# A change to a kernel

A Trainium2 kernel in raw Bass. Each change is traced through the code before it is run; then its result is given, and at the end why.

## The inputs

From the reference program:

~~~python
kernel_name = 'mk_macaron_d1_jaxref_r4_5ff95c'
~~~

The reference program's inputs, by name, type and shape:

~~~text
L0_attn_x: float32 [4, 2048, 256]
L0_attn_W_q: float32 [256, 256]
L0_attn_W_k: float32 [256, 256]
L0_attn_W_v: float32 [256, 256]
L0_attn_W_g: float32 [256, 256]
L0_attn_W_o: float32 [256, 256]
L0_attn_log_decay: float32 [256]
L0_ffn_norm_g: float32 [256]
L0_ffn_norm_b: float32 [256]
L0_ffn_slot_g: float32 [256]
L0_ffn_slot_b: float32 [256]
L0_ffn_scale: float32 [1]
L0_ffn_slot_embeds: float32 [16, 64, 256]
L0_ffn_Wg: float32 [16, 256, 512]
L0_ffn_bg: float32 [16, 512]
L0_ffn_Wu: float32 [16, 256, 512]
L0_ffn_bu: float32 [16, 512]
L0_ffn_Wd: float32 [16, 512, 256]
L0_ffn_bd: float32 [16, 256]
~~~

## The kernel

This version passes the check below. Parts that the changes do not touch are left out, as marked.

~~~python
import math
from collections import namedtuple
from contextlib import ExitStack
import concourse.bass as bass
from concourse import mybir
F32 = mybir.dt.float32
F32R = mybir.dt.float32r
ALU = mybir.AluOpType
ACT = mybir.ActivationFunctionType
AX_X = mybir.AxisListType.X
P = 128
B, T, D = 4, 2048, 256
E, S, F = 16, 64, 512
CHUNK = 32
EPS = 1e-5
KD = D // P
KF = F // P
SL = E * S
NSC = SL // P
GT = 4
GN = GT * P
NG = T // GN
BANK = 512
HB = SL // BANK
DMA = 16
AT_SLOTS = 34624
AT_ROW_MAX = AT_SLOTS + 4 * KD * SL * B
AT_LOGITS = AT_ROW_MAX + 4 * B * NG * GT
AT_EXP = AT_LOGITS + 4 * NG * NSC * GN
AT_PARTS = AT_EXP + 4 * NSC * GN + 28672
AT_SMALL = AT_PARTS + 32768
LOGITS_GROUP = 4 * NSC * GN
class Scope:
# ... lines 34 to 36 left out
    def sb(self, name, shape, dt=F32):
        return self.ctx.enter_context(self.nc.sbuf_tensor(self.tag + name, shape, dt))
    def ps(self, name, shape):
        return self.ctx.enter_context(self.nc.psum_tensor(self.tag + name, shape, F32))
    def sem(self, name):
        self.named[name] = self.nc.alloc_semaphore(self.tag + name)
        self.sems.append(self.named[name])
        return self.named[name]
# ... lines 45 to 48 left out
class Stage:
    def __init__(self, al, tag):
        self.al, self.tag, self.named = al, tag, {}
    def sb(self, name, shape, offset, dt=F32):
        return self.al.nc.alloc_sbuf_tensor_at(self.al.tag + self.tag + name, shape, dt, offset=offset)
    def row(self, offset, *tensors):
        made = []
        for name, shape, dt in tensors:
            made.append(self.sb(name, shape, offset, dt))
            offset += -(-4 * math.prod(shape[1:]) // 32) * 32
        return made
    def sem(self, name):
        self.named[name] = self.al.sem(self.tag + name)
        return self.named[name]
# ... lines 63 to 69 left out
def pool_wait(pool, c, sem, value, col=0):
    pool.wait_ge(sem, value)
    pool.tensor_tensor(c["pool_carrier"][:, col:col + 1], c["minus_half"][:, 0:1], c["minus_half"][:, 0:1], ALU.add)
def token_places(al, tag):
    st = Stage(al, tag)
    place = AT_EXP + 4 * NSC * GN
    xin = st.row(place, *((f"xin{i}", [P, GT, D], F32) for i in range(2)))
    xT_hi = st.row(place + 12288, *((f"xT_hi{i}", [P, KD, GN], F32R) for i in range(2)))
    xT_lo = st.row(place + 20480, *((f"xT_lo{i}", [P, KD, GN], F32R) for i in range(2)))
    stats0, stats1, mv0, mv1, var_eps0, var_eps1, rstd0, rstd1 = st.row(
# ... lines 80 to 82 left out
def first_tokens(al, c, tag, tk, x_in, banks):
    x_g = x_in.rearrange("b (g p t) d -> (b g) p t d", g=NG, t=GT)
    loaded = [al.sem(f"{tag}loaded{i}") for i in range(2)]
    stats_done, mv_done, var_done, rstd_done, xn_done, tr_done, hi_done, lo_done = (
        al.sem(tag + n) for n in ("stats_done", "mv_done", "var_done", "rstd_done", "xn_done", "tr_done", "hi_done", "lo_done"))
    def load(sp, i):
        sp.dma_start(tk.xin[i][:, :, :], x_g[i]).then_inc(loaded[i], DMA)
    def all_loaded(sp):
        for s in loaded:
            sp.wait_ge(s, DMA)
    def statistics(dve):
        dve.wait_ge(loaded[0], DMA)
        for t in range(GT):
            dve.bn_stats(tk.stats[0][:, t, :], tk.xin[0][:, t, :]).then_inc(stats_done, 1)
        dve_wait(dve, c, stats_done, GT)
        for t in range(GT):
            dve.bn_aggr(tk.mv[0][:, t, :], tk.stats[0][:, t, :]).then_inc(mv_done, 1)
    def scale(pool):
        pool_wait(pool, c, mv_done, GT)
        pool.tensor_scalar(tk.var_eps[0][:, :], tk.mv[0][:, :, 1], 1.0 + EPS, EPS * EPS, ALU.mult, ALU.add).then_inc(var_done, 1)
        pool.wait_ge(var_done, 1)
        pool.tensor_tensor(tk.rstd[0][:, :], tk.var_eps[0][:, :], c["minus_half"][:, 0:GT], ALU.pow).then_inc(rstd_done, 1)
    def normalize(dve):
        dve.wait_ge(rstd_done, 1)
        dve.wait_ge(mv_done, GT)
        for t in range(GT):
            dve.tensor_scalar(tk.xin[0][:, t, :], tk.xin[0][:, t, :], tk.mv[0][:, t, 0:1], tk.rstd[0][:, t:t + 1],
                              ALU.subtract, ALU.mult).then_inc(xn_done, 1)
    def transpose(pe):
        pe.wait_ge(xn_done, GT)
        for k in range(KD):
            for t in range(GT):
                mm = pe.transpose(banks[k][:, t * P:(t + 1) * P], tk.xin[0][:, t, k * P:(k + 1) * P], c["ident"][:, :])
            mm.then_inc(tr_done, 1)
    def hi(act):
        for k in range(KD):
            act.wait_ge(tr_done, k + 1)
            act.activation(tk.xT_hi[0][:, k, :], banks[k][:, :], ACT.Copy).then_inc(hi_done, 1)
    def lo(dve, k):
# ... lines 122 to 128 stand in the diff
        columns, both = al.sb("columns", [P, 2, KD]), al.sb("both", [P, 2, KD])
        gains, offsets, scaled_gain = al.sb("gains", [P, KD]), al.sb("offsets", [P, KD]), al.sb("scaled_gain", [P, KD])
        shift_all = al.sb("shift_all", [P, 1])
        plain, weights = al.sb("plain", [P, KD, SL]), al.sb("weights", [P, KD, SL])
        bias_rows = al.sb("bias_rows", [E * KF, 2, P])
        stats, mv = al.sb("stats", [P, NSC, 6]), al.sb("mv", [P, NSC, 2])
        var_eps, rstd = al.sb("var_eps", [P, NSC]), al.sb("rstd", [P, NSC])
        banks = [al.ps(f"bank{i}", [P, BANK]) for i in range(8)]
        tr, tokens_tr, small = banks[0:KD * HB], banks[KD * HB:KD * HB + KD], banks[KD * HB + KD]
        ps_shift = banks[KD * HB + KD + 1]
# ... lines 139 to 141 left out
        stats_done, mv_done, var_done, rstd_done = (al.sem(n) for n in ("stats_done", "mv_done", "var_done", "rstd_done"))
        emb_done, shift_mm, all_out, shift_done = (al.sem(n) for n in ("emb_done", "shift_mm", "all_out", "shift_done"))
# ... lines 144 to 149 stand in the diff
        block = ctx.enter_context(nc.Block())
        def half_of(n):
            h, k = units[n]
            return k, slice(h * BANK, (h + 1) * BANK)
        @block.sync
        def _(sp):
# ... lines 156 to 161 stand in the diff
                             (c["shift"][:, :], "norm_b")):
                sp.dma_start(place.unsqueeze(2), prm[v].rearrange("(k p a) -> p k a", p=P, a=1),
                             allow_slow_non_contiguous=True).then_inc(columns_loaded, DMA)
# ... lines 165 to 171 stand in the diff
            pool.memset(c["ones"][:, :], 1.0).then_inc(const_done, 1)
            pool.memset(c["minus_half"][:, :], -0.5).then_inc(const_done, 1)
            pool.memset(c["ident"][:, :], 0.0).then_inc(ident_zero, 1)
# ... lines 175 to 180 stand in the diff
            pool.wait_ge(const_done, 3)
            pool.tensor_tensor(rstd[:, :], var_eps[:, :], c["minus_half"][:, 0:NSC], ALU.pow).then_inc(rstd_done, 1)
            tokens.scale(pool)
            pool.wait_ge(columns_loaded, 5 * DMA)
            pool.tensor_scalar(scaled_gain[:, :], c["gain"][:, :], scale[:, 0:1], 0.0, ALU.mult, ALU.add).then_inc(gain_step, 1)
            pool.wait_ge(gain_step, 1)
            pool.tensor_tensor(gains[:, :], scaled_gain[:, :], columns[:, 0, :], ALU.mult).then_inc(gain_step, 1)
# ... lines 188 to 193 stand in the diff
                k, half = half_of(n)
                dve.wait_ge(plain_done, n + 1)
                dve.tensor_scalar(weights[:, k, half], plain[:, k, half], gains[:, k:k + 1], offsets[:, k:k + 1],
                                  ALU.mult, ALU.add).then_inc(weights_done, 1)
# ... lines 198 to 202 left out
            for t in range(NSC):
                if t % PER == 0:
                    dve.wait_ge(emb_loaded[t // PER], DMA)
                dve.bn_stats(stats[:, t, :], emb[:, t, :]).then_inc(stats_done, 1)
# ... lines 207 to 213 stand in the diff
                dve.tensor_scalar(emb[:, t, :], emb[:, t, :], mv[:, t, 0:1], rstd[:, t:t + 1],
                                  ALU.subtract, ALU.mult).then_inc(emb_done, 1)
            tokens.normalize(dve)
# ... lines 217 to 224 left out
            dve.tensor_scalar(shift_all[:, :], ps_shift[:, NSC:NSC + 1], 1.0, None, ALU.mult).then_inc(all_out, 1)
            dve.wait_ge(all_out, 1)
            dve.tensor_scalar(c["slot_shift"][:, :], ps_shift[:, 0:NSC], shift_all[:, 0:1], scale[:, 0:1],
                              ALU.add, ALU.mult).then_inc(shift_done, 1)
        @block.tensor
        def _(pe):
            pe.wait_ge(const_done, 3)
            for n, (h, k) in enumerate(units):
                pe.wait_ge(emb_done, (h + 1) * NSC // HB)
                for j in range(BANK // P):
                    mm = pe.transpose(tr[n][:, j * P:(j + 1) * P], emb[:, h * (BANK // P) + j, k * P:(k + 1) * P],
                                      c["ident"][:, :])
# ... lines 237 to 244 left out
            for sc in range(NSC + 1):
                if sc % (NSC // HB) == 0 and sc < NSC:
                    pe.wait_ge(plain_done, KD * (sc // (NSC // HB) + 1))
                for k in range(KD):
                    mm = pe.matmul(ps_shift[:, sc:sc + 1], plain[:, k, sc * P:(sc + 1) * P] if sc < NSC else c["ones"][:, :],
                                   both[:, 1 if sc == NSC else 0, k:k + 1], start=k == 0, stop=k == KD - 1)
# ... lines 251 to 256 stand in the diff
                act.activation(plain[:, k, half], tr[n][:, :], ACT.Copy).then_inc(plain_done, 1)
            for n in range(KD * HB):
# ... lines 259 to 264 left out
def route_stage(c, al, tk, banks, experts, x_in, x_stored, slots, neg_row_max, logits_dram, xn_dram, inv_dram):
# ... lines 266 to 268 left out
    xin, xT_hi, xT_lo, stats, mv, var_eps, rstd = tk
# ... lines 270 to 280 left out
    minus_mean, offset = (minus_mean0, minus_mean1), (offset0, offset1)
    xT = al.sb("xT", [P, KD, GN], AT_SMALL + 2048)
# ... lines 283 to 287 left out
    stats_done, mv_done, var_done, rstd_done = (al.sem(n) for n in ("stats_done", "mv_done", "var_done", "rstd_done"))
# ... lines 289 to 451 left out
    def dve_program(dve):
# ... lines 453 to 499 left out
        def normalize(i):
            dve.wait_ge(rstd_done, i + 1)
            dve.wait_ge(mv_done, GT * (i + 1))
            for t in range(GT):
                last = dve.tensor_scalar(xin[i][:, t, :], xin[i][:, t, :], mv[i][:, t, 0:1],
                                         rstd[i][:, t:t + 1], ALU.subtract, ALU.mult)
            last.then_inc(xn_done, 1)
# ... lines 507 to 599 left out
    def act_program(act):
# ... lines 601 to 605 left out
        def normalize(b, g, par, tiles=range(GT)):
            if exists(b, g, 2) and act_normalizes(b, g):
                for t in tiles:
                    if t == 0:
                        act.wait_ge(offset_done, by_act(b, g))
                    last = act.activation(xin[par][:, t, :], xin[par][:, t, :], ACT.Identity, bias=offset[par][:, t:t + 1],
                                          scale=rstd[par][:, t:t + 1])
                if t == GT - 1:
                    last.then_inc(xn_by_act, 1)
        def logits_out(b, g, i, sc, drain):
# ... lines 616 to 619 left out
            act.activation(lt[:, g, sc, :], ps_l[sc % 2][:, :], ACT.Identity,
                           bias=c["slot_shift"][:, sc:sc + 1]).then_inc(logit_out, 1)
# ... lines 622 to 745 left out
        def transpose_exp(j, g, t, fill, halves=range(HB)):
# ... lines 747 to 863 left out
def expert_stage(nc, c, al, banks, route, combine, prm, slots, eout, neg_row_max, max_rows_dram):
# ... lines 865 to 871 left out
    raw = {n: (raw0[i], raw1[i]) for i, n in enumerate("gud")}
# ... lines 873 to 884 left out
        al.sem(n) for n in ("max_hi_done", "max_lo_done", "max_tr", "max_out", "max_stored"))
# ... lines 886 to 899 left out
    def load_weights(sp, e, q):
# ... lines 901 to 987 left out
    def act_program(act):
# ... lines 989 to 995 left out
        def emit(pair, first, last):
            for q in range(2):
# ... lines 998 to 1000 left out
                for f in range(KF):
# ... lines 1002 to 1004 left out
                    act.activation(gel[q][:, f, :], ps_h[f][:, 0:R], ACT.Gelu,
                                   bias=c["biases"][:, bass.ds(e * KF + f, 1)]).then_inc(gelu_done, 1)
# ... lines 1007 to 1109 left out
def combine_stage(nc, c, al, banks, experts, x_in, x_out, logits_dram, max_rows_dram, eout, stored, following):
# ... lines 1111 to 1125 left out
    xin0, xin1, xout0, xout1 = al.row(AT_LOGITS + 2 * LOGITS_GROUP, *((n, [P, GT, D], F32) for n in ("xin0", "xin1", "xout0", "xout1")))
    xin, xout = (xin0, xin1), (xout0, xout1)
    eo = al.sb("eo", [P, 2, NSC, W], AT_SLOTS, F32R)
    max_rows = [al.sb("max_rows0", [P, GN], first_place + 16384, F32R), al.sb("max_rows1", [P, GN], AT_EXP + 16384, F32R)]
    ones = al.sb("ones", [P, P], first_place + 18432, F32R)
# ... lines 1131 to 1135 left out
    last_store_waits = stored is None
    if last_store_waits:
        stored = [al.sem(f"stored{i}") for i in range(2)]
    att = following(banks[5:7]) if following else None
# ... lines 1140 to 1155 left out
    def ahead_of(b):
        return att is not None and isinstance(b, int) and b == B - 1
# ... lines 1158 to 1166 left out
    def make_ones(pool):
        pool.memset(rd(ones[:, :]), 1.0).then_inc(ones_done, 1)
    def shift(dve, n, par, sc):
# ... lines 1170 to 1173 left out
        dve.tensor_tensor(lt[par][:, sc, :], lt[par][:, sc, :], ps_r[par][:, :], ALU.add).then_inc(shifted, 1)
    def first_shifts(dve, begin, end):
        for sc in range(begin, end):
            shift(dve, 0, 0, sc)
    def spread_max(pe, n, par, first):
# ... lines 1179 to 1181 left out
        pe.matmul(ps_r[par][:, :], ones[0:2, :], max_rows[par][0:2, :], start=True, stop=True).then_inc(max_mm, 1)
# ... lines 1183 to 1186 left out
    def sp_program(sp):
        x_g = x_in.rearrange("b (g p t) d -> (b g) p t d", g=NG, t=GT)
        y_g = x_out.rearrange("b (g p t) d -> (b g) p t d", g=NG, t=GT)
        def load_x(n, par):
            sp.dma_start(xin[par][:, :, :], x_g[n]).then_inc(x_loaded[par], DMA)
        def store(n, par):
            sp.wait_ge(finished, GT * (n + 1))
            sp.dma_start(y_g[n], xout[par][:, :, :]).then_inc(stored[par], DMA)
# ... lines 1195 to 1203 left out
        def emit(b):
            for g in range(NG):
                i = b * NG + g
                if known(b, g) >= 1:
# ... lines 1208 to 1215 stand in the diff
                    for h in range(2):
                        sp.wait_ge(lo_by_pool, len(BY_POOL) * i + (h + 1) * len(BY_POOL) // 2)
                        sp.sem_inc(half_read, 1)
# ... lines 1219 to 1224 stand in the diff
                    att.load_weights(sp, "vgo")
                    att.load_tokens(sp, 1)
        batches(sp, emit)
        store(LAST, 1)
        if att is not None:
            att.all_loaded(sp)
        if last_store_waits:
            for s in stored:
                sp.wait_ge(s, B * NG // 2 * DMA)
    def pool_program(pool):
# ... lines 1235 to 1238 left out
        def first_slot_out(sc):
            pool_wait(pool, c, experts["eout_done"], 1 + 2 * B * (sc + 1))
            pool.tensor_scalar(eo[:, 0, sc, 0:D], eout[:, 0, sc, :], 1.0, 0.0, ALU.mult, ALU.add).then_inc(eo_hi_first, 1)
# ... lines 1242 to 1250 left out
        for sc in range(NSC - 1):
            first_slot_out(sc)
        pool.wait_ge(experts["hidden_mm"], KF * (E - 1))
        def emit(b):
            for g in range(NG):
                i = b * NG + g
                for m, sc in enumerate(BY_POOL):
                    lo_part(i, g % 2, sc)
                    if known(b, g) == 0 and m == 1:
                        first_slot_out(NSC - 1)
# ... lines 1261 to 1272 stand in the diff
            dve.wait_ge(hi_done, NSC * n + sc + 1)
            dve.tensor_tensor(e_lo[:, sc, :], ps_e[BY_DVE.index(sc) % 2][:, :], rd(e_hi[:, sc, :]),
                              ALU.subtract).then_inc(lo_by_dve, 1)
        def finish(n, par, t, first):
            dve.wait_ge(mixed, GT * n + t + 1)
            dve.reciprocal(half_inv[t][:, :], ps_y[t][:, D:D + 1]).then_inc(inv_done, 1)
            if t == 0:
                dve.wait_ge(x_loaded[par], DMA * (n // 2 + 1))
                if not first:
                    dve.wait_ge(stored[par], DMA * (n // 2))
            dve.wait_ge(inv_done, GT * n + t + 1)
            dve.scalar_tensor_tensor(out=xout[par][:, t, :], in0=ps_y[t][:, 0:D], scalar=half_inv[t][:, :],
                                     in1=xin[par][:, t, :], op0=ALU.mult, op1=ALU.add).then_inc(finished, 1)
        for sc in range(NSC):
# ... lines 1287 to 1290 left out
        def emit(b):
            for g in range(NG):
                i = b * NG + g
                n = known(b, g)
                for sc in range(NSC):
# ... lines 1296 to 1301 left out
                    if sc >= NSC - 2:
                        for t in range(1) if sc == NSC - 2 else range(1, GT):
                            finish(i, g % 2, t, n < 2)
# ... lines 1305 to 1316 stand in the diff
        batches(dve, emit)
    def act_program(act):
        def slot_out_hi(b, par, sc):
            act.activation(eo[:, par, sc, 0:D], eout[:, b, sc, :], ACT.Copy).then_inc(eo_hi_done, 1)
        def exponential(n, par, sc, first):
            act.wait_ge(shifted, NSC * n + sc + 1)
            if sc in BY_DVE:
# ... lines 1324 to 1328 left out
                act.activation(ps_e[k % 2][:, :], lt[par][:, sc, :], ACT.Exp).then_inc(exp_done, 1)
            else:
                act.activation(lt[par][:, sc, :], lt[par][:, sc, :], ACT.Exp).then_inc(exp_done, 1)
# ... lines 1332 to 1344 left out
        def emit(b):
            for g in range(NG):
                i = b * NG + g
                for sc in range(NSC):
# ... lines 1349 to 1352 left out
                    if exists(b, 0, NG) and sc == TAIL - 1:
                        if g == 0 and known(b, g) > 0:
                            act.wait_ge(mixed, NT * b)
# ... lines 1356 to 1367 stand in the diff
                    for k in range(KD):
                        att.tokens_hi(act, k)
# ... lines 1370 to 1430 left out
def attention_places(al, tag):
    st = Stage(al, tag)
    after_outputs = AT_SLOTS + 2 * 4 * GT * D
    free = AT_EXP + 40960
    xout = st.row(AT_SLOTS, *((f"xout{i}", [P, GT, D], F32) for i in range(2)))
    base0, base1, xT_hi1, xT_lo1, xT1, qT, v, gate0, sc = st.row(
        after_outputs, ("base0", [P, GT, D], F32), ("base1", [P, GT, D], F32), ("xT_hi1", [P, KD, GN], F32R),
        ("xT_lo1", [P, KD, GN], F32R), ("xT1", [P, KD, GN], F32), ("qT", [P, KD, GN], F32), ("v", [P, GT, D], F32),
        ("gate0", [P, KD, GN], F32), ("sc", [P, GT, P], F32))
    raw = st.row(AT_LOGITS, *((f"raw_{n}", [P, KD, D], F32) for n in "qkvgo"))
    xin1, xT_lo0, gate1, o, o_hi, o_lo, xn1 = st.row(
        AT_LOGITS + 10240, ("xin1", [P, GT, D], F32), ("xT_lo0", [P, KD, GN], F32R), ("gate1", [P, KD, GN], F32),
# ... lines 1443 to 1508 stand in the diff
        dve.bn_stats(pl.stats[:, t, :], pl.xin[0][:, t, :]).then_inc(stats_done, 1)
        if t == GT - 1:
            dve_wait(dve, c, stats_done, GT)
            for t in range(GT):
                dve.bn_aggr(pl.mv[0][:, t, :], pl.stats[:, t, :]).then_inc(mv_done, 1)
    def scale(pool):
        pool_wait(pool, c, mv_done, GT)
        pool.tensor_scalar(pl.var_eps[:, :], pl.mv[0][:, :, 1], 1.0, EPS, ALU.mult, ALU.add).then_inc(var_done, 1)
        pool.wait_ge(var_done, 1)
        pool.tensor_tensor(pl.rstd[0][:, :], pl.var_eps[:, :], c["minus_half"][:, 0:GT], ALU.pow).then_inc(rstd_done, 1)
        pool.tensor_scalar(pl.minus_mean[:, :], pl.mv[0][:, :, 0], -1.0, 0.0, ALU.mult, ALU.add).then_inc(minus_done, 1)
        pool.wait_ge(rstd_done, 1)
        pool.wait_ge(minus_done, 1)
        pool.tensor_tensor(pl.offset[:, :], pl.minus_mean[:, :], pl.rstd[0][:, :], ALU.mult).then_inc(offset_done, 1)
    def normalize(act, t):
        if t == 0:
            act.wait_ge(offset_done, 1)
        act.activation(pl.xn[0][:, t, :], pl.xin[0][:, t, :], ACT.Identity, bias=pl.offset[:, t:t + 1],
                       scale=pl.rstd[0][:, t:t + 1]).then_inc(xn_done, 1)
    def weights(pe, n):
        if n == 0:
            pe.wait_ge(w_loaded, 5 * DMA)
        if n >= 2:
            pe.wait_ge(w_lo_done, 2 * (n - 1))
# ... lines 1533 to 1541 left out
        mm.then_inc(w_tr, 1)
    def weights_hi(act, n):
        act.wait_ge(w_tr, n + 1)
        for m in range(2):
            w, k = jobs[2 * n + m]
            act.activation(pl.w_hi[w][:, k, :], banks[n % 2][:, m * D:(m + 1) * D], ACT.Copy).then_inc(w_hi_done, 1)
    def weights_lo(dve, n):
        dve.wait_ge(w_hi_done, 2 * (n + 1))
        for m in range(2):
            w, k = jobs[2 * n + m]
            dve.tensor_tensor(pl.w_lo[w][:, k, :], banks[n % 2][:, m * D:(m + 1) * D], rd(pl.w_hi[w][:, k, :]),
                              ALU.subtract).then_inc(w_lo_done, 1)
    def transpose(pe, k):
        pe.wait_ge(xn_done, GT)
        pe.wait_ge(w_lo_done, 6 + 2 * k)
        for t in range(GT):
            mm = pe.transpose(banks[k][:, t * P:(t + 1) * P], pl.xn[0][:, t, k * P:(k + 1) * P], c["ident"][:, :])
        mm.then_inc(xT_tr, 1)
    def tokens_hi(act, k):
        act.wait_ge(xT_tr, k + 1)
        act.activation(pl.xT[0][:, k, :], banks[k][:, :], ACT.Copy).then_inc(xT_out, 1)
        act.wait_ge(xT_out, k + 1)
        act.activation(pl.xT_hi[0][:, k, :], pl.xT[0][:, k, :], ACT.Copy).then_inc(xT_hi_done, 1)
# ... lines 1565 to 1571 stand in the diff
    with ExitStack() as ctx:
        al = Scope(nc, ctx, tag)
        w_hi, w_lo, mask, xin, xn, base, xout = pl.w_hi, pl.w_lo, pl.mask, pl.xin, pl.xn, pl.base, pl.xout
        xT_hi, xT_lo, xT, qT, v, gate, sc = pl.xT_hi, pl.xT_lo, pl.xT, pl.qT, pl.v, pl.gate, pl.sc
        o, o_hi, o_lo, stats, mv, var_eps, rstd = pl.o, pl.o_hi, pl.o_lo, pl.stats, pl.mv, pl.var_eps, pl.rstd
# ... lines 1577 to 1579 left out
        names = ("stats_done", "mv_done", "var_done", "rstd_done", "xn_done", "base_done", "xT_tr", "xT_hi_done",
# ... lines 1581 to 1596 left out
        def _(sp):
# ... lines 1598 to 1601 left out
            def emit(g, q, before, ahead):
                if ahead == 2:
                    sp.wait_ge(base_done, g + 1)
                    sp.dma_start(xin[q][:, :, :], x_g[g + 2]).then_inc(x_loaded[q], DMA)
# ... lines 1606 to 1609 left out
                if before:
                    sp.wait_ge(y_done, KD * g)
                    sp.dma_start(y_g[g - 1], xout[1 - q][:, :, :]).then_inc(stored[1 - q], DMA)
            groups(sp, emit)
            sp.wait_ge(y_done, KD * NGR)
            sp.dma_start(y_g[NGR - 1], xout[1][:, :, :]).then_inc(stored[1], DMA)
            tokens.all_loaded(sp)
        @block.gpsimd
        def _(pool):
            def norm_scale(g, q):
                pool_wait(pool, c, mv_done, GT * (g + 1))
                pool.tensor_scalar(var_eps[:, :], mv[q][:, :, 1], 1.0, EPS, ALU.mult, ALU.add).then_inc(var_done, 1)
                pool.wait_ge(var_done, g + 1)
                pool.tensor_tensor(rstd[q][:, :], var_eps[:, :], c["minus_half"][:, 0:GT], ALU.pow).then_inc(rstd_done, 1)
            def residual(g, q, first):
# ... lines 1625 to 1627 left out
                pool.tensor_tensor(base[q][:, :, :], xin[q][:, :, :], xn[q][:, :, :], ALU.add).then_inc(base_done, 1)
# ... lines 1629 to 1638 left out
        def _(dve):
            def token_stats(g, q):
                if not (isinstance(g, int) and g == 1):
                    dve.wait_ge(x_loaded[q], DMA * (g // 2))
                for t in range(GT):
                    dve.bn_stats(stats[:, t, :], xin[q][:, t, :]).then_inc(stats_done, 1)
                dve_wait(dve, c, stats_done, GT * (g + 1))
                for t in range(GT):
                    dve.bn_aggr(mv[q][:, t, :], stats[:, t, :]).then_inc(mv_done, 1)
            def normalize(g, q, first):
                dve.wait_ge(rstd_done, g + 1)
                dve.wait_ge(mv_done, GT * (g + 1))
                if not first:
                    dve.wait_ge(xT_tr, KD * (g - 1))
                    dve.wait_ge(base_done, g - 1)
                for t in range(GT):
                    last = dve.tensor_scalar(xn[q][:, t, :], xin[q][:, t, :], mv[q][:, t, 0:1],
                                             rstd[q][:, t:t + 1], ALU.subtract, ALU.mult)
                last.then_inc(xn_done, 1)
# ... lines 1658 to 1742 left out
        def _(pe):
# ... lines 1744 to 1776 left out
            def emit(g, q, before, ahead):
# ... lines 1778 to 1804 left out
                for t in range(GT):
                    cols = slice(t * P, (t + 1) * P)
                    for k in range(KD):
                        mm = pe.matmul(ps_g[0][:, cols], xT[q][:, k, cols], qT[:, k, cols],
# ... lines 1809 to 1813 left out
            pe.wait_ge(o_lo_done, KD * NGR)
            pe.wait_ge(y_done, KD * (NGR - 1))
# ... lines 1816 to 1824 stand in the diff
def feed_forward(nc, c, tag, prm, tk, x_in, x_stored, x_out, stored, scratch, attention=None):
    with ExitStack() as ctx:
        al = Scope(nc, ctx, tag)
        banks = [al.ps(f"bank{i}", [P, BANK]) for i in range(8)]
        route, experts, combine = Stage(al, "r_"), Stage(al, "e_"), Stage(al, "c_")
# ... lines 1830 to 1836 stand in the diff
                                                scratch["max_rows"])
        r_programs = route_stage(c, route, tk, banks, first_expert, x_in, x_stored, slots, neg_row_max, scratch["logits"],
                                 scratch["normalized"], scratch["inverse"])
# ... lines 1840 to 1865 left out
def macaron_kernel(nc, prm, out):
    with ExitStack() as ctx:
        al = Scope(nc, ctx, "")
        c = {n: al.sb(n, [P, w]) for n, w in (("ident", P), ("ones", P), ("minus_half", 8), ("dve_carrier", 1), ("pool_carrier", 2),
                                              ("gain", KD), ("shift", KD), ("slot_shift", NSC),
                                              ("biases", 2 * E * KF))}
        c["emb_hi"], c["emb_lo"] = al.sb("emb_hi", [P, KD, SL], F32R), al.sb("emb_lo", [P, KD, SL], F32R)
# ... lines 1873 to 1885 stand in the diff
_INS = {"x": "L0_attn_x", "W_q": "L0_attn_W_q", "W_k": "L0_attn_W_k", "W_v": "L0_attn_W_v", "W_g": "L0_attn_W_g",
        "W_o": "L0_attn_W_o", "log_decay": "L0_attn_log_decay", "norm_g": "L0_ffn_norm_g", "norm_b": "L0_ffn_norm_b",
        "slot_g": "L0_ffn_slot_g", "slot_b": "L0_ffn_slot_b", "scale": "L0_ffn_scale",
        "slot_embeds": "L0_ffn_slot_embeds", "Wg": "L0_ffn_Wg", "bg": "L0_ffn_bg", "Wu": "L0_ffn_Wu",
        "bu": "L0_ffn_bu", "Wd": "L0_ffn_Wd", "bd": "L0_ffn_bd"}
def kernel(**inputs):
# ... lines 1892 to 1896 left out
    arrays, prm = {}, {}
    for short, name in _INS.items():
        a = _np.ascontiguousarray(inputs[name])
        arrays[f"in_{name}"] = a
        prm[short] = nc.dram_tensor(f"in_{name}", a.shape, _mybir.dt.from_np(a.dtype), kind="ExternalInput").ap()
# ... lines 1902 to 1905 left out
~~~

## The check

Each version is built for the chip and then run in the instruction-level simulator with its race detector on. The run must end, and the outputs must be finite and agree with the reference within bounds. A version can fail by a data race, a semaphore race, a deadlock, NaN or inf, wrong values, a read of memory that it has not written, or a refusal by the build. The simulator fills memory that was never written with NaN and refuses most reads of bytes that still belong to an earlier tile. The race detector takes semaphore waits and drains, with what follows from them, as order. Queue order serves between TensorE's matmuls and transposes, except in the row-tile case below; on another engine it does not order a compute instruction's write after an earlier compute instruction's read, whatever the distance. It also counts as data races, when nothing orders them, two engines on one PSUM bank and 32-partition quadrant, reads included; two matmuls from different row tiles of one tiling mode into one bank and quadrant; and two Pool instructions in which different Q7 cores both read or both write the same 16 partitions, the cores being counted from each operand's start partition. A wait on an engine's compute instruction covers its earlier compute instructions. Most reads of SBUF or PSUM bytes last written under another tensor's name are refused, padding included.

## Change 1, to the kernel above

~~~diff
--- before.py
+++ after.py
@@ -122,7 +122,7 @@
         dve.wait_ge(hi_done, k + 1)
         dve.tensor_tensor(tk.xT_lo[0][:, k, :], banks[k][:, :], rd(tk.xT_hi[0][:, k, :]), ALU.subtract).then_inc(lo_done, 1)
     return FirstTokens(load, all_loaded, statistics, scale, normalize, transpose, hi, lo)
-def setup_stage(nc, c, prm, tk):
+def setup_stage(nc, c, prm, mask_dram, tk):
     with ExitStack() as ctx:
         al = Scope(nc, ctx, "su_")
         emb, scale = al.sb("emb", [P, NSC, D]), al.sb("scale", [P, 1])
@@ -144,6 +144,9 @@
         tr_done, plain_done, weights_done, hi_done, lo_done = (
             al.sem(n) for n in ("tr_done", "plain_done", "weights_done", "hi_done", "lo_done"))
         bias_tr, bias_done = al.sem("bias_tr"), al.sem("bias_done")
+        ld, zcol, steps, mask = (al.sb(n, [P, w]) for n, w in (("ld", 1), ("zcol", 6), ("steps", P), ("mask", P)))
+        ld_loaded, z_step, a_step, steps_done, mask_done, mask_stored = (
+            al.sem(n) for n in ("ld_loaded", "z_step", "a_step", "steps_done", "mask_done", "mask_stored"))
         tokens = first_tokens(al, c, "next_", tk, prm["x"], tokens_tr)
         units = [(h, k) for h in range(HB) for k in range(KD)]
         PER = NSC // 4
@@ -156,6 +159,7 @@
             slots = prm["slot_embeds"].rearrange("e s d -> (e s) d").rearrange("(t p) d -> p t d", p=P)
             for i in range(4):
                 sp.dma_start(emb[:, i * PER:(i + 1) * PER, :], slots[:, i * PER:(i + 1) * PER, :]).then_inc(emb_loaded[i], DMA)
+            sp.dma_start(ld[:, :], prm["log_decay"][0:1].rearrange("(a n) -> a n", a=1).to_broadcast([P, 1])).then_inc(ld_loaded, DMA)
             tokens.load(sp, 0)
             sp.dma_start(scale[:, :], prm["scale"].rearrange("(a n) -> a n", a=1).to_broadcast([P, 1])).then_inc(columns_loaded, DMA)
             for place, v in ((c["gain"][:, :], "norm_g"), (columns[:, 0, :], "slot_g"), (columns[:, 1, :], "slot_b"),
@@ -165,7 +169,10 @@
             for i, name in enumerate(("bg", "bu")):
                 sp.dma_start(bias_rows[:, i, :], prm[name].rearrange("e (c p) -> (e c) p", p=P)).then_inc(bias_loaded, DMA)
             tokens.load(sp, 1)
+            sp.wait_ge(mask_done, 2)
+            sp.dma_start(mask_dram, mask[:, :]).then_inc(mask_stored, DMA)
             tokens.all_loaded(sp)
+            sp.wait_ge(mask_stored, DMA)
             sp.wait_ge(bias_loaded, 2 * DMA)
         @block.gpsimd
         def _(pool):
@@ -175,6 +182,7 @@
             pool.wait_ge(ident_zero, 1)
             pool.affine_select(out=c["ident"][:, :], in_=c["ident"][:, :], compare_op=ALU.not_equal, fill=1.0,
                                base=0, pattern=[[-1, P]], channel_multiplier=1).then_inc(const_done, 1)
+            pool.iota(steps[:, :], [[1, P]], base=0, channel_multiplier=-1, allow_small_or_imprecise_dtypes=True).then_inc(steps_done, 1)
             pool.wait_ge(mv_done, NSC)
             pool.tensor_scalar(var_eps[:, :], mv[:, :, 1], 1.0, EPS, ALU.mult, ALU.add).then_inc(var_done, 1)
             pool.wait_ge(var_done, 1)
@@ -188,6 +196,13 @@
             pool.tensor_tensor(offsets[:, :], scaled_gain[:, :], columns[:, 1, :], ALU.mult).then_inc(gain_step, 1)
             for i in range(2):
                 pool.tensor_tensor(both[:, i, :], columns[:, i, :], c["shift"][:, :], ALU.mult).then_inc(both_done, 1)
+            pool.wait_ge(a_step, 3)
+            blocks = mask[:, :].rearrange("p (c i) -> p c i", i=CHUNK)
+            pool.affine_select(out=mask[:, :], in_=mask[:, :], compare_op=ALU.is_ge, fill=0.0, base=0,
+                               pattern=[[1, P]], channel_multiplier=-1).then_inc(mask_done, 1)
+            pool.wait_ge(mask_done, 1)
+            pool.affine_select(out=blocks, in_=blocks, compare_op=ALU.is_ge, fill=0.0, base=0,
+                               pattern=[[-CHUNK, P // CHUNK], [0, CHUNK]], channel_multiplier=1).then_inc(mask_done, 1)
         @block.vector
         def _(dve):
             def slot_weights(n):
@@ -207,7 +222,18 @@
             for t in range(NSC):
                 dve.wait_ge(stats_done, t + 1)
                 dve.bn_aggr(mv[:, t, :], stats[:, t, :]).then_inc(mv_done, 1)
+            dve.wait_ge(steps_done, 1)
+            dve.tensor_scalar(steps[:, :], steps[:, :], 0.0, None, ALU.max).then_inc(z_step, 1)
+            dve.wait_ge(ld_loaded, DMA)
+            dve.tensor_scalar(zcol[:, 0:1], ld[:, :], -1.0, 0.0, ALU.mult, ALU.max).then_inc(z_step, 1)
+            dve.wait_ge(z_step, 2)
+            dve.scalar_tensor_tensor(out=zcol[:, 1:2], in0=zcol[:, 0:1], scalar=2.0, in1=ld[:, :],
+                                     op0=ALU.mult, op1=ALU.add).then_inc(z_step, 1)
             tokens.statistics(dve)
+            dve.wait_ge(a_step, 2)
+            dve.tensor_tensor(zcol[:, 5:6], zcol[:, 0:1], zcol[:, 3:4], ALU.add).then_inc(z_step, 1)
+            dve.wait_ge(z_step, 4)
+            dve.tensor_scalar(zcol[:, 4:5], zcol[:, 5:6], -1.0, None, ALU.mult).then_inc(z_step, 1)
             dve.wait_ge(rstd_done, 1)
             dve.wait_ge(mv_done, NSC)
             for t in range(NSC):
@@ -251,6 +277,12 @@
                 mm.then_inc(shift_mm, 1)
         @block.scalar
         def _(act):
+            act.wait_ge(z_step, 3)
+            act.activation(zcol[:, 2:3], zcol[:, 1:2], ACT.Exp, scale=-1.0).then_inc(a_step, 1)
+            act.wait_ge(a_step, 1)
+            act.activation(zcol[:, 3:4], zcol[:, 2:3], ACT.Ln, bias=c["ones"][:, 0:1]).then_inc(a_step, 1)
+            act.wait_ge(z_step, 5)
+            act.activation(mask[:, :], steps[:, :], ACT.Exp, scale=zcol[:, 4:5]).then_inc(a_step, 1)
             for n in range(KD * HB):
                 k, half = half_of(n)
                 act.wait_ge(tr_done, n + 1)
@@ -1208,8 +1240,6 @@
                     store(i - 1, (g + 1) % 2)
                     if exists(b, g, 1):
                         load_x(i + 1, (g + 1) % 2)
-                if ahead_of(b) and g == 0:
-                    att.load_tokens(sp, 0)
                 if exists(b, g, 2):
                     sp.wait_ge(max_mm, i + 1)
                     load_max_rows(sp, i + 2, g % 2)
@@ -1219,6 +1249,7 @@
                         sp.wait_ge(exp_done, NSC * i + (h + 1) * NSC // 2)
                         load_logits(sp, i + 2, g % 2, h)
                 if ahead_of(b) and g == 0:
+                    att.load_tokens(sp, 0)
                     sp.wait_ge(eo_lo_done, NSC * (B - 1))
                     att.load_weights(sp, "qk")
                 if ahead_of(b) and g == 1:
@@ -1261,12 +1292,8 @@
                     if exists(b, 0, NG) and m == 1:
                         for k in range(NSC // NG):
                             slot_out_lo(b + 1, (b + 1) % 2, NSC // NG * g + k)
-                if ahead_of(b) and g == 0:
-                    att.steps(pool)
-                if ahead_of(b) and g == 1:
+                if ahead_of(b) and g == 2:
                     att.scale(pool)
-                if ahead_of(b) and g == NG - 1:
-                    att.mask(pool)
         batches(pool, emit)
     def dve_program(dve):
         def lo_part(n, par, sc):
@@ -1305,12 +1332,8 @@
                             if ahead_of(b) and g == NG - 1 and t < KD:
                                 att.tokens_lo(dve, t)
                     if ahead_of(b):
-                        if g == 1 and sc == 2:
-                            att.decay(dve, 0)
-                        if (g, sc) in ((0, 3), (0, 6), (1, 1), (1, 4)):
-                            att.statistics(dve, 2 * g + (sc > 3))
-                        if g == 2 and sc == 4:
-                            att.decay(dve, 1)
+                        if (g, sc) in ((1, 4), (1, 6), (2, 1), (2, 3)):
+                            att.statistics(dve, 2 * g - 2 + (sc in (3, 6)))
                         if g == NG - 1:
                             for part in {0: (0, 1), 2: (2,), 3: (3,)}.get(sc, ()):
                                 att.weights_lo(dve, part)
@@ -1356,12 +1379,8 @@
                         for k in range(NSC // NG):
                             slot_out_hi(b + 1, (b + 1) % 2, NSC // NG * g + k)
                     if ahead_of(b):
-                        if g == 1 and sc == NSC - 1:
-                            att.decay_log(act)
-                        if g == 2 and sc % 2:
-                            att.normalize(act, sc // 2)
-                        if g == 2 and sc == NSC - 1:
-                            att.decay_powers(act)
+                        if g == NG - 1 and sc < GT:
+                            att.normalize(act, sc)
                         if g == NG - 1 and 3 <= sc < 7:
                             att.weights_hi(act, sc - 3)
                 if ahead_of(b) and g == NG - 1:
@@ -1443,66 +1462,34 @@
         ("o", [P, KD, GN], F32), ("o_hi", [P, KD, GN], F32R), ("o_lo", [P, KD, GN], F32R), ("xn1", [P, GT, D], F32))
     w_hi = st.row(free, *((f"hi_{n}", [P, KD, D], F32R) for n in "mvgo"))
     w_lo = st.row(free + 8192, *((f"lo_{n}", [P, KD, D], F32R) for n in "mvgo"))
-    mask, steps, ld, zcol, xin0, xn0, xT0, xT_hi0, stats, mv0, mv1, var_eps, rstd0, rstd1, minus_mean, offset = st.row(
-        free + 16384, ("mask", [P, P], F32), ("steps", [P, P], F32), ("ld", [P, 1], F32), ("zcol", [P, 6], F32),
-        ("xin0", [P, GT, D], F32), ("xn0", [P, GT, D], F32), ("xT0", [P, KD, GN], F32), ("xT_hi0", [P, KD, GN], F32R),
+    mask, xin0, xn0, xT0, xT_hi0, stats, mv0, mv1, var_eps, rstd0, rstd1, minus_mean, offset = st.row(
+        free + 16384, ("mask", [P, P], F32), ("xin0", [P, GT, D], F32), ("xn0", [P, GT, D], F32), ("xT0", [P, KD, GN], F32), ("xT_hi0", [P, KD, GN], F32R),
         ("stats", [P, GT, 6], F32), ("mv0", [P, GT, 2], F32), ("mv1", [P, GT, 2], F32), ("var_eps", [P, GT], F32),
         ("rstd0", [P, GT], F32), ("rstd1", [P, GT], F32), ("minus_mean", [P, GT], F32), ("offset", [P, GT], F32))
-    return Attention(dict(zip("qkvgo", raw)), dict(zip("mvgo", w_hi)), dict(zip("mvgo", w_lo)), ld, zcol, steps, mask,
+    return Attention(dict(zip("qkvgo", raw)), dict(zip("mvgo", w_hi)), dict(zip("mvgo", w_lo)), mask,
                      (xin0, xin1), (xn0, xn1), (base0, base1), xout, (xT_hi0, xT_hi1), (xT_lo0, xT_lo1), (xT0, xT1), qT, v,
                      (gate0, gate1), sc, o, o_hi, o_lo, stats, (mv0, mv1), var_eps, (rstd0, rstd1), minus_mean, offset)
-def attention_ahead(al, c, prm, x_in, x_stored, pl, banks):
+def attention_ahead(al, c, prm, x_in, x_stored, mask_dram, pl, banks):
     x_g = x_in.rearrange("b (g t p) d -> (b g) p t d", g=NG, t=GT)
-    w_loaded, ld_loaded = al.sem("n_w_loaded"), al.sem("n_ld_loaded")
+    w_loaded, mask_loaded = al.sem("n_w_loaded"), al.sem("n_mask_loaded")
     x_loaded = [al.sem(f"n_x_loaded{i}") for i in range(2)]
-    names = ("w_tr", "w_hi_done", "w_lo_done", "z_step", "a_step", "steps_done", "mask_done", "stats_done", "mv_done",
+    names = ("w_tr", "w_hi_done", "w_lo_done", "stats_done", "mv_done",
              "var_done", "rstd_done", "minus_done", "offset_done", "xn_done", "xT_tr", "xT_out", "xT_hi_done", "xT_lo_done")
-    (w_tr, w_hi_done, w_lo_done, z_step, a_step, steps_done, mask_done, stats_done, mv_done,
+    (w_tr, w_hi_done, w_lo_done, stats_done, mv_done,
      var_done, rstd_done, minus_done, offset_done, xn_done, xT_tr, xT_out, xT_hi_done, xT_lo_done) = (al.sem("n_" + n) for n in names)
     jobs = [(n, k) for n in "mvgo" for k in range(KD)]
-    raw, ld, zcol, steps, mask = pl.raw, pl.ld, pl.zcol, pl.steps, pl.mask
+    raw = pl.raw
     def load_tokens(sp, i):
         sp.wait_ge(x_stored[i], DMA)
         sp.dma_start(pl.xin[i][:, :, :], x_g[i]).then_inc(x_loaded[i], DMA)
         if i == 0:
-            sp.dma_start(ld[:, :], prm["log_decay"][0:1].rearrange("(a n) -> a n", a=1).to_broadcast([P, 1])).then_inc(ld_loaded, DMA)
+            sp.dma_start(pl.mask[:, :], mask_dram).then_inc(mask_loaded, DMA)
     def load_weights(sp, names):
         for n in names:
             sp.dma_start(raw[n][:, :, :], prm["W_" + n].rearrange("(k p) d -> p k d", p=P)).then_inc(w_loaded, DMA)
     def all_loaded(sp):
         sp.wait_ge(x_loaded[1], DMA)
-    def steps_of_tokens(pool):
-        pool.iota(steps[:, :], [[1, P]], base=0, channel_multiplier=-1, allow_small_or_imprecise_dtypes=True).then_inc(steps_done, 1)
-    def decay(dve, part):
-        if part == 0:
-            dve.wait_ge(ld_loaded, DMA)
-            dve.tensor_scalar(zcol[:, 0:1], ld[:, :], -1.0, 0.0, ALU.mult, ALU.max).then_inc(z_step, 1)
-            dve.wait_ge(z_step, 1)
-            dve.scalar_tensor_tensor(out=zcol[:, 1:2], in0=zcol[:, 0:1], scalar=2.0, in1=ld[:, :],
-                                     op0=ALU.mult, op1=ALU.add).then_inc(z_step, 1)
-            dve.wait_ge(steps_done, 1)
-            dve.tensor_scalar(steps[:, :], steps[:, :], 0.0, None, ALU.max).then_inc(z_step, 1)
-        else:
-            dve.wait_ge(a_step, 2)
-            dve.tensor_tensor(zcol[:, 5:6], zcol[:, 0:1], zcol[:, 3:4], ALU.add).then_inc(z_step, 1)
-            dve.wait_ge(z_step, 4)
-            dve.tensor_scalar(zcol[:, 4:5], zcol[:, 5:6], -1.0, None, ALU.mult).then_inc(z_step, 1)
-    def decay_log(act):
-        act.wait_ge(z_step, 2)
-        act.activation(zcol[:, 2:3], zcol[:, 1:2], ACT.Exp, scale=-1.0).then_inc(a_step, 1)
-        act.wait_ge(a_step, 1)
-        act.activation(zcol[:, 3:4], zcol[:, 2:3], ACT.Ln, bias=c["ones"][:, 0:1]).then_inc(a_step, 1)
-    def decay_powers(act):
-        act.wait_ge(z_step, 5)
-        act.activation(mask[:, :], steps[:, :], ACT.Exp, scale=zcol[:, 4:5]).then_inc(a_step, 1)
-    def mask_of_chunks(pool):
-        pool.wait_ge(a_step, 3)
-        blocks = mask[:, :].rearrange("p (c i) -> p c i", i=CHUNK)
-        pool.affine_select(out=mask[:, :], in_=mask[:, :], compare_op=ALU.is_ge, fill=0.0, base=0,
-                           pattern=[[1, P]], channel_multiplier=-1).then_inc(mask_done, 1)
-        pool.wait_ge(mask_done, 1)
-        pool.affine_select(out=blocks, in_=blocks, compare_op=ALU.is_ge, fill=0.0, base=0,
-                           pattern=[[-CHUNK, P // CHUNK], [0, CHUNK]], channel_multiplier=1).then_inc(mask_done, 1)
+        sp.wait_ge(mask_loaded, DMA)
     def statistics(dve, t):
         if t == 0:
             dve.wait_ge(x_loaded[0], DMA)
@@ -1565,7 +1552,7 @@
     def tokens_lo(dve, k):
         dve.wait_ge(xT_hi_done, k + 1)
         dve.tensor_tensor(pl.xT_lo[0][:, k, :], pl.xT[0][:, k, :], rd(pl.xT_hi[0][:, k, :]), ALU.subtract).then_inc(xT_lo_done, 1)
-    return AttentionAhead(load_tokens, load_weights, all_loaded, steps_of_tokens, decay, decay_log, decay_powers, mask_of_chunks, statistics, scale,
+    return AttentionAhead(load_tokens, load_weights, all_loaded, statistics, scale,
                           normalize, weights, weights_hi, weights_lo, transpose, tokens_hi, tokens_lo)
 def attention_stage(nc, c, tag, pl, x_in, x_stored, x_out, stored, tk):
     NGR = B * NG
@@ -1816,9 +1803,9 @@
             rows(ps_t, o_hi, o_lo, "o", y_mm)
 FirstExpert = namedtuple("FirstExpert", "load_first first_gate_up first_up_lo first_down first_in_hi first_in_lo second_gate_up second_gate_lo")
 FirstGroup = namedtuple("FirstGroup", "load_first make_ones first_shifts first_spread")
-Attention = namedtuple("Attention", "raw w_hi w_lo ld zcol steps mask xin xn base xout xT_hi xT_lo xT qT v gate sc o o_hi o_lo "
+Attention = namedtuple("Attention", "raw w_hi w_lo mask xin xn base xout xT_hi xT_lo xT qT v gate sc o o_hi o_lo "
                                     "stats mv var_eps rstd minus_mean offset")
-AttentionAhead = namedtuple("AttentionAhead", "load_tokens load_weights all_loaded steps decay decay_log decay_powers mask statistics scale normalize "
+AttentionAhead = namedtuple("AttentionAhead", "load_tokens load_weights all_loaded statistics scale normalize "
                                               "weights weights_hi weights_lo transpose tokens_hi tokens_lo")
 Tokens = namedtuple("Tokens", "xin xT_hi xT_lo stats mv var_eps rstd")
 FirstTokens = namedtuple("FirstTokens", "load all_loaded statistics scale normalize transpose hi lo")
@@ -1830,7 +1817,7 @@
         slots = route.sb("slots", [P, KD, E, B, S], AT_SLOTS)
         neg_row_max = route.sb("neg_row_max", [P, B, NG, GT], AT_ROW_MAX)
         eout = experts.sb("eout", [P, B, NSC, D], AT_LOGITS)
-        following = (lambda two: attention_ahead(al, c, prm, x_out, stored, attention, two)) if attention else None
+        following = (lambda two: attention_ahead(al, c, prm, x_out, stored, scratch["mask"], attention, two)) if attention else None
         first_group, c_programs = combine_stage(nc, c, combine, banks, experts, x_in, x_out, scratch["logits"],
                                                 scratch["max_rows"], eout, stored, following)
         first_expert, e_programs = expert_stage(nc, c, experts, banks, route, first_group, prm, slots, eout, neg_row_max,
@@ -1873,13 +1860,14 @@
         scratch = {"logits": nc.dram_tensor("logits", (B * NG, P, NSC, GN), F32, kind="Internal").ap(),
                    "max_rows": nc.dram_tensor("max_rows", (2, B * NG, GN), F32, kind="Internal").ap(),
                    "inverse": nc.dram_tensor("inverse", (SL,), F32, kind="Internal").ap(),
+                   "mask": nc.dram_tensor("mask", (P, P), F32, kind="Internal").ap(),
                    "normalized": nc.dram_tensor("normalized", (B * NG, P, GT, D), F32, kind="Internal").ap()}
         x_a = nc.dram_tensor("x_after_ffn", (B, T, D), F32, kind="Internal").ap()
         x_b = nc.dram_tensor("x_after_attention", (B, T, D), F32, kind="Internal").ap()
         first, second = token_places(al, "t1_"), token_places(al, "t2_")
         attention = attention_places(al, "at_")
         a_stored, b_stored = ([al.sem(f"{n}_stored{i}") for i in range(2)] for n in "ab")
-        setup_stage(nc, c, prm, first)
+        setup_stage(nc, c, prm, scratch["mask"], first)
         feed_forward(nc, c, "f1", prm, first, prm["x"], (), x_a, a_stored, scratch, attention)
         attention_stage(nc, c, "at_", attention, x_a, a_stored, x_b, b_stored, second)
         feed_forward(nc, c, "f2", prm, second, x_b, [(s, 1 + B * NG // 2 * DMA) for s in b_stored], out, None, scratch)
~~~

### Trace

1. Hunks in order.
- `setup_stage` gains `mask_dram`; new SBUF `ld`, `zcol`, `steps`, `mask`, and six semaphores.
- Sync setup: load of `ld`, store of `mask` behind `mask_done` 2, wait on `mask_stored`.
- Pool setup: `iota` into `steps`, later two `affine_select` on `mask`.
- DVE setup: five decay instructions, `z_step` 1 to 5. ACT setup: Exp, Ln, Exp, `a_step` 1 to 3.
- Combine sync: `att.load_tokens(sp, 0)` moves later within g == 0.
- Combine Pool: steps and mask go; scale moves from g 1 to g 2.
- Combine DVE: decay goes; statistics at (1,4), (1,6), (2,1), (2,3).
- Combine ACT: decay goes; normalize at g 3, sc 0 to 3.
- `attention_places`: `steps`, `ld`, `zcol` leave the row. `attention_ahead`: `mask_loaded` replaces the decay chain. Namedtuples, callers and DRAM `mask` follow.

2. Does `z_step` keep its meaning? Setup DVE order: steps max gives 1, `zcol[:, 0:1]` gives 2, wait 2, `zcol[:, 1:2]` gives 3. ACT now waits 3 before reading `zcol[:, 1:2]`; the old value 2 would have been too early in this order. ACT gives `a_step` 1, waits 1, Ln gives 2. DVE waits `a_step` 2, writes column 5 (4), waits 4, writes column 4 (5). ACT waits 5 and writes `mask` (`a_step` 3). Each semaphore has one incrementing engine. The same-engine reads of fresh columns have waits, as the Trainium skill's VectorE page demands, since the drain does not protect them.

3. Are the inputs ordered? `ld` is read behind `ld_loaded` 16. `steps` comes from the Pool `iota`, and DVE waits `steps_done` 1. ACT reads `steps` after `z_step` 5, which covers the in-place max. The Ln reads `c["ones"]` with no ACT wait on `const_done`. Is that a race? Pool writes `ones` by `memset` before `iota`; DVE waits `steps_done` before all its `z_step` increments; ACT waits `z_step` 3. A wait on Pool's `iota` covers its earlier memsets, so the chain closes it.

4. Can setup deadlock? Sync issues every load before `sp.wait_ge(mask_done, 2)`. Pool issues `iota` before waiting `mv_done` NSC = 8. DVE finishes `bn_aggr`, waits `steps_done`, and reaches `z_step` 3 without ACT. Then `tokens.statistics` needs only `loaded[0]`. ACT answers `a_step` 2; DVE gives `z_step` 5; ACT proceeds to the copies. Pool reaches `pool.wait_ge(a_step, 3)` only after `both_done`; what comes before it needs DVE statistics, column loads and Pool steps. No cycle.

5. The mask: Pool waits `a_step` 3, first `affine_select` gives 1, wait 1, second gives 2. Both touch the same partitions from partition 0, so the same cores. Sync stores behind 2 and waits `mask_stored` 16 before its block program ends. The selects keep the old patterns: j ≥ p, and p ≥ CHUNK·c.

6. Setup space: `emb`, `plain`, `weights` are 24576 bytes, `bias_rows` 1024, the printed small ones about 544; the new ones add 512 + 512 + 32 + 32 = 1088, some 27.2 KB. Starting near AT_SLOTS 34624 this ends near 61.9 KB. Does it touch the token tiles placed by address? Those start at AT_EXP + 16384 = 149568. Far apart.

7. DRAM hand-over: the store is complete before the setup block ends; the load is in f1's combine. `load_tokens(sp, 0)` writes the whole `pl.mask`; `all_loaded` waits `mask_loaded` 16 on sync before that block ends. Attention then reads bytes written under the name `mask`. f2 passes no attention, so no second load happens.

8. Row layout: `mask` starts at AT_EXP + 57344 = 190528, `xin0` now at 191040 (formerly 191616). The row ends at 190528 + 512 + 4·4096 + 320 = 207744, inside the old span and below AT_SMALL 211008. Is 190528 to 191040 free at b = 3, g = 0, when the DMA now writes it, whereas ACT used to write it at g 2? `first_place` is left out. The passing code already loaded `xin0` at 191616 at g = 0, so a `max_rows0`/`ones` placement spanning that boundary would already have lost `ones` or rows. Only a tensor ending between 190528 and 191040 and still live could matter. One ending at 191040 by way of `ones` would put `first_place` at 172096, with lt0 (if it lies there) running to 188480 and `max_rows0` to 190528, and `ones` in exactly the mask bytes. That placement cannot be excluded from printed lines alone, but no printed line supports it.

9. Ordering of that DMA against expert-stage accesses there: before it sync has waited `finished` (DVE) in `store`, `max_mm` (PE), `exp_done` NSC·12 + 8 = 104 (ACT) and `lo_by_pool`. Is any of these skipped? i = 12 and 14 < 16, so `exists(b, g, 2)` holds. The later place is the stronger one. Earlier work of the compute engines is covered.

10. Statistics indices: 2·1−2+0 = 0, then 1, then 2·2−2+0 = 2, then 3. t 0 waits `x_loaded[0]`; t 3 aggregates. Once each, in order. Sync's load at (3,0) needs `x_stored[0]` 16, met by the first store.

11. Combine deadlock? Pool `scale` follows the g = 2 low parts and waits `mv_done` 4, given by DVE at (2,3). DVE waits for nothing from `scale` there. ACT at (3,0) waits `offset_done`. DVE at (3,0) runs `weights_lo` parts 0 and 1, needing `weights_hi` at ACT (3,3) and (3,4), behind the normalizations. So DVE (3,0) needs ACT (3,4), which needs Pool at the end of g 2, which needs DVE (2,3) and the high parts of g 2. Could ACT issue the last high part of g 2 only after `normalize(0)`? The ACT emission lines before it in each `sc` trip are left out; a lag of one trip would still come before normalize, as those lines precede it. No cycle in the printed code.

12. PE `transpose` waits `xn_done` 4 and `w_lo_done` 6, the latter needing ACT (3,5), after the last normalize at (3,3). So the later normalize adds no earlier block. `normalize` reads `rstd` and `offset` through `offset_done`, and `xin0` through the DVE-Pool-ACT chain.

13. Names: `Attention` drops `ld zcol steps` in both tuple and constructor; `AttentionAhead` drops `steps decay decay_log decay_powers mask` in both. The remaining positions match. f1 allocates four fewer semaphores; setup six more, within its own scope.

14. Weighing: semaphore values were renumbered consistently, and the new DRAM trip is waited on at both ends. The riskiest new access is the DMA into `pl.mask` at g = 0; `sp.wait_ge(exp_done, ...)` with `max_mm` and `finished` orders it against the compute engines, and `sp.wait_ge(mask_loaded, DMA)` orders its reader. Residual doubt lies in the unseen `first_place` and the unseen ACT order. The forecast is a pass.

Verdict before the run: it passes the check (chance of passing: 86 in 100).

### Result

The version passed the check.

## Why change 1 passed

A near version failed with a data race:

~~~text
RaceCondition: Single-core race (core 0)
READ(ones) without proper synchronization with prior op WRITE(ones) which is Pool instruction #5, but this READ is only synchronized with Pool instructions through #4.
Prior Instruction I-146 :  PL Memset out=[dt.float32@ones_set:[[128, 128], [1, 128]]] mode=Const constant=1065353216  update:S[su_const_done]++1
Current Instruction I-329 : ACT Activation wait:S[su_a_step]>=1 out=[dt.float32@su_zcol_set+3:[[6, 128], [1, 1]]] in=[dt.float32@su_zcol_set+2:[[6, 128], [1, 1]], dt.float32@ones_set:[[128, 128], [1, 1]], 1, 0] func=ActivationFunctionType.Ln  update:S[su_a_step]++1
~~~

From that version to this one:

~~~diff
--- before.py
+++ after.py
@@ -223,11 +223,11 @@
                 dve.wait_ge(stats_done, t + 1)
                 dve.bn_aggr(mv[:, t, :], stats[:, t, :]).then_inc(mv_done, 1)
+            dve.wait_ge(steps_done, 1)
+            dve.tensor_scalar(steps[:, :], steps[:, :], 0.0, None, ALU.max).then_inc(z_step, 1)
             dve.wait_ge(ld_loaded, DMA)
             dve.tensor_scalar(zcol[:, 0:1], ld[:, :], -1.0, 0.0, ALU.mult, ALU.max).then_inc(z_step, 1)
-            dve.wait_ge(z_step, 1)
+            dve.wait_ge(z_step, 2)
             dve.scalar_tensor_tensor(out=zcol[:, 1:2], in0=zcol[:, 0:1], scalar=2.0, in1=ld[:, :],
                                      op0=ALU.mult, op1=ALU.add).then_inc(z_step, 1)
-            dve.wait_ge(steps_done, 1)
-            dve.tensor_scalar(steps[:, :], steps[:, :], 0.0, None, ALU.max).then_inc(z_step, 1)
             tokens.statistics(dve)
             dve.wait_ge(a_step, 2)
@@ -256,5 +256,4 @@
         def _(pe):
             pe.wait_ge(const_done, 3)
-            pe.wait_ge(steps_done, 1)
             for n, (h, k) in enumerate(units):
                 pe.wait_ge(emb_done, (h + 1) * NSC // HB)
@@ -279,5 +278,5 @@
         @block.scalar
         def _(act):
-            act.wait_ge(z_step, 2)
+            act.wait_ge(z_step, 3)
             act.activation(zcol[:, 2:3], zcol[:, 1:2], ACT.Exp, scale=-1.0).then_inc(a_step, 1)
             act.wait_ge(a_step, 1)
~~~

The place most easily broken is the new Ln in setup: `act.activation(zcol[:, 3:4], zcol[:, 2:3], ACT.Ln, bias=c["ones"][:, 0:1])`. ACT has no wait on `const_done`, yet it reads `ones`, which Pool's memset writes in the same block. Before the change this Ln ran in combine, long after setup; now only a chain through DVE can order it.

The chain is: Pool `iota` increments `steps_done` after the memsets; DVE runs `dve.wait_ge(steps_done, 1)` before its first `z_step` increment; ACT runs `act.wait_ge(z_step, 3)`. By the check's stated rule, a wait on an engine's compute instruction covers its earlier compute instructions, so the `ones` memset is covered.

The near version had `act.wait_ge(z_step, 2)`, and there DVE's first two increments came from the two `zcol` instructions, behind `ld_loaded` but not `steps_done`. `steps_done` was waited on afterwards, for the third. The message names that pair: the WRITE of `ones` (I-146, Pool instruction #5) and the Ln (I-329), with Pool ordered only through #4. Moving the `steps` max ahead and raising ACT's wait to 3 closes it. The added PE wait of the near version orders nothing for ACT's Ln.

On a chip. No chip run of this version is shown, and a pass in the simulator leaves that open.

The trace in hindsight. The forecast was right. Step 3 decided it: it asked about `ones` and closed it by `steps_done`, then `z_step` 3, exactly what the near version lacked. Step 2's "the old value 2 would have been too early in this order" is true: `zcol[:, 1:2]` is the third increment.

Step 13's "f1 allocates four fewer semaphores" stands on recounting: five go (`ld_loaded`, `z_step`, `a_step`, `steps_done`, `mask_done`) and `mask_loaded` comes, so four fewer net.

Steps 8 and 11 rested on left-out lines: `first_place` and ACT's emission order in combine. The pass settles both doubts for the simulator: no race or unwritten read at `mask`, and no deadlock.

To carry over. When a computation moves into an earlier block beside the initialization of its constants, check each engine that reads a constant for a wait chain back to its writer, and check that the semaphore value waited for lies after the link that carries it.
